# A change to a kernel

A Trainium2 kernel in raw Bass. Each change is traced through the code before it is run; then its result is given, and at the end why.

## The inputs

From the reference program:

~~~python
kernel_name = 'mk_vit_tower_d1_tok_img768_r4_dde462'
~~~

The reference program's inputs, by name, type and shape:

~~~text
x: float32 [2, 3, 64, 64]
L0_tok_ln_gamma: float32 [144]
L0_tok_ln_beta: float32 [144]
L0_tok_W: float32 [144, 192]
L0_tok_b: float32 [192]
L0_attn_W_attn: float32 [192, 576]
L0_attn_b_attn: float32 [576]
L0_attn_W_proj: float32 [192, 192]
L0_attn_b_proj: float32 [192]
L0_ffn_router_w: float32 [192, 4]
L0_ffn_router_b: float32 [4]
L0_ffn_w1: float32 [4, 192, 192]
L0_ffn_b1: float32 [4, 192]
L0_ffn_w2: float32 [4, 192, 192]
L0_ffn_b2: float32 [4, 192]
~~~

## The kernel

This version passes the check below. Parts that the changes do not touch are left out, as marked.

~~~python
import concourse.bass as bass
from concourse import mybir
from contextlib import ExitStack
def vit_tower(nc, x, tok_gamma, tok_beta, tok_w, tok_b, w_attn, b_attn, w_proj, b_proj,
              router_w, router_b, w1, b1, w2, b2, out):
    fp32 = mybir.dt.float32
    fp32r = mybir.dt.float32r
    bf16 = mybir.dt.bfloat16
    ALU = mybir.AluOpType
    ACT = mybir.ActivationFunctionType
    AX = mybir.AxisListType
    P = 128
    B, C, IMG, _ = x.shape
    PATCH = 4
    SHIFT = PATCH // 2
    G = IMG // PATCH
    ROWS = C * PATCH
    KINDS = 3
    FK = ROWS * PATCH
    F = KINDS * FK
    FB = F - P
    D = tok_w.shape[1]
    DB = D - P
    S = G * G
    TPB = S // P
    NT = B * TPB
    TOK = B * S
    H = 12
    HS = D // H
    HG = 4
    NG = H // HG
    UNITS = B * NG
    PAIRS = H // 2
    SLOT = 4 * HS
    NE, HID = router_w.shape[1], w1.shape[2]
    NH = NE * HID
    HC = NH // P
    TOK_EPS = 1e-5
# ... lines 39 to 46 stand in the diff
        def sb(name, shape, dt=fp32):
            return ctx.enter_context(nc.sbuf_tensor(name, shape, dt))
        def sem(name):
            return ctx.enter_context(nc.semaphore(name))
# ... lines 51 to 56 left out
        tokw_b = sb("tokw_b", [P, D])
# ... lines 58 to 75 stand in the diff
        b2_hi = sb("b2_hi", [P, D], fp32r)
        b2_lo = sb("b2_lo", [P, D], fp32r)
        ident = sb("ident", [P, P])
        ident_r = sb("ident_r", [P, P], fp32r)
# ... lines 80 to 86 stand in the diff
        first_wins = sb("first_wins", [P, TPB, NE])
        stats = sb("stats", [P, NT, 6])
# ... lines 89 to 107 stand in the diff
        onehot_t = sb("onehot_t", [P, TOK], fp32r)
        hidden = sb("hidden", [P, B, HC, S])
        skip = sb("skip", [P, NT, D])
        result = sb("result", [P, NT, D])
# ... lines 112 to 135 stand in the diff
            n = BIG.index(what)
            return n % 2, n // 2
        def small_use(what):
            w = 0 if what in SMALL[0] else 1
            return w, SMALL[w].index(what)
# ... lines 141 to 145 left out
        tokw_in, qkvw_in, projw_in, rw_in = sem("tokw_in"), sem("qkvw_in"), sem("projw_in"), sem("rw_in")
        projb_in, h_biased = sem("projb_in"), sem("h_biased")
        w1_in, w2_in, b2_in = sem("w1_in"), sem("w2_in"), sem("b2_in")
        gb_in = sem("gb_in")
        consts = sem("consts")
        idents = sem("idents")
        ones_set = sem("ones_set")
        ftb_full, ftb_done = sem("ftb_full"), sem("ftb_done")
        stats_done, aggr_done = sem("stats_done"), sem("aggr_done")
# ... lines 155 to 158 left out
        xn_done = sem("xn_done")
        ft_done = sem("ft_done")
        hi_done, lo_done = sem("hi_done"), sem("lo_done")
        turn_full = sem("turn_full")
        turned = [sem(f"turned{g}") for g in range(NG)]
        max_split = sem("max_split")
        maxt_done = sem("maxt_done")
# ... lines 166 to 178 stand in the diff
        xhi_done, xagain_done, xlo_done = sem("xhi_done"), sem("xagain_done"), sem("xlo_done")
# ... lines 180 to 185 left out
        big_full = [sem(f"big_full{i}") for i in range(2)]
        small_full = [sem(f"small_full{i}") for i in range(2)]
        h_in, h_out, logit_in, max_done = sem("h_in"), sem("h_out"), sem("logit_in"), sem("max_done")
        warm_set, recip_done, proj_zero = sem("warm_set"), sem("recip_done"), sem("proj_zero")
        block = ctx.enter_context(nc.Block())
        def qk_area(t):
            if t == NT - 1:
                return small[small_use(("qkv", t))[0]][:, 0:2 * D]
            return big[big_use(("qkv", t))[0]][:, 0:2 * D]
        def v_area(t):
# ... lines 196 to 201 stand in the diff
                return small_full[w], n + 1
# ... lines 203 to 209 left out
        def cols(t):
            return slice(P * t, P * t + P)
# ... lines 212 to 215 left out
        def load_chunks(queue, dst, rows, done, blocks=1):
            for c, p0, r0, r1 in ((0, 0, 0, P), (1, 0, P, D), (1, DB, P, D)):
                d = dst[p0:p0 + r1 - r0, c, :]
                if blocks > 1:
                    d = d.rearrange("d (e n) -> d e n", e=blocks)
                queue.dma_start(d, rows(slice(r0, r1))).then_inc(done, 16)
        @block.sync
        def _(sp):
# ... lines 224 to 230 left out
            sp.wait_ge(tokw_zero, 1)
            sp.dma_start(tokw_b[0:FB, :], planes[P // 16:]).then_inc(tokw_in, 16)
            sp.wait_ge(patches_done, 4)
# ... lines 234 to 247 stand in the diff
            sp.dma_start(w2_sb[:], w2.rearrange("e n d -> (e n) d").rearrange("(c p) d -> p c d", p=P))\
                .then_inc(w2_in, 16)
# ... lines 250 to 263 stand in the diff
                sp.wait_ge(result_done, t + 1)
                sp.dma_start(out[t // TPB, cols(t % TPB), :], result[:, t, :]).then_inc(out_done, 16)
            sp.wait_ge(out_done, 16 * NT)
        @block.gpsimd
        def _(pool):
            step = [0]
            def link(ins):
                step[0] += 1
                ins.then_inc(pool_step, 1)
                pool.wait_ge(pool_step, step[0])
# ... lines 274 to 276 left out
            nc.gpsimd.tensor_copy(ident_b[:], ident[:]).then_inc(idents, 1)
            link(nc.gpsimd.memset(minus_half[:], -0.5))
# ... lines 279 to 296 stand in the diff
            link(nc.gpsimd.memset(expert_rows[:], 0.0))
            ev = expert_rows[:].rearrange("e (f n) -> e f n", f=NE)
# ... lines 299 to 301 left out
            def rstds(t0, t1):
                n_rstd[0] += 1
                pool.wait_ge(var_done, n_rstd[0])
                nc.gpsimd.tensor_tensor(rstd[:, t0:t1], var_eps[:, t0:t1], minus_half[:, 0:t1 - t0], ALU.pow).then_inc(rstd_done, 1)
# ... lines 306 to 318 left out
            def bias_added(b):
                pool.wait_ge(projb_in, 16)
                pool.wait_ge(xn_done, NT + TPB * b + TPB)
                s = slice(TPB * b, TPB * b + TPB)
                nc.gpsimd.tensor_tensor(h[:, s, :], h[:, s, :], projb[:].unsqueeze(1).to_broadcast([P, TPB, D]),
# ... lines 324 to 346 stand in the diff
                    skips(n)
        @block.scalar
        def _(act):
# ... lines 350 to 370 left out
            def small_in(what):
                w, n = small_use(what)
                act.wait_ge(small_full[w], n + 1)
                return w
            def tok_turned(t):
# ... lines 376 to 381 stand in the diff
            def x_again(n, t0, t1):
                act.wait_ge(xhi_done, n)
                c = slice(P * t0, P * t1)
                nc.scalar.activation(xt[DB:, 3, c], xt[DB:, 1, c].bitcast(fp32), ACT.Copy)\
                    .then_inc(xagain_done, t1 - t0)
            def split_high(t):
# ... lines 388 to 393 left out
                nc.scalar.activation(halves[:, t % 2, 0:H, 1:3, :], q.unsqueeze(2).to_broadcast([P, H, 2, HS]),
                                     ACT.Copy).then_inc(hi_done, 1)
                nc.scalar.activation(halves[:, t % 2, H:2 * H, 1:4:2, :],
                                     k.unsqueeze(2).to_broadcast([P, H, 2, HS]), ACT.Copy).then_inc(hi_done, 1)
# ... lines 398 to 404 stand in the diff
                    if g == 0:
# ... lines 406 to 425 left out
            def gelu(n):
                b, c = n // (HC // 2), n % (HC // 2) * 2
                a, _ = big_use(("hidden", b))
                act.wait_ge(hidden_full, n + 1)
# ... lines 430 to 446 stand in the diff
                        act.wait_ge(ffn_rows_zero, 3)
# ... lines 448 to 461 stand in the diff
                    values_in(n)
                if stage == "turn":
                    turned_halves(n)
                if stage == "max_t":
                    max_rows(n)
# ... lines 467 to 477 stand in the diff
        def _(dve):
            step = [0]
            def link(ins):
                step[0] += 1
                ins.then_inc(dve_step, 1)
                dve.wait_ge(dve_step, step[0])
            def small_in(what):
                w, n = small_use(what)
                dve.wait_ge(small_full[w], n + 1)
                return w
            def big_in(what):
                a, n = big_use(what)
                dve.wait_ge(big_full[a], n + 1)
# ... lines 491 to 496 stand in the diff
            dve.wait_ge(idents, 1)
            nc.vector.tensor_copy(ident_r[:], ident[:]).then_inc(idents, 1)
            nc.vector.memset(projw[:], 0.0).then_inc(proj_zero, 1)
# ... lines 500 to 516 left out
            def variances(t0, t1, eps):
                ts = range(t0, t1)
                stats_of[0] += t1 - t0
                dve.wait_ge(stats_done, stats_of[0])
                for t in ts:
                    nc.vector.bn_aggr(mv[:, t, :], stats[:, t, :]).then_inc(aggr_done, 1)
                dve.wait_ge(aggr_done, stats_of[0])
                nc.vector.tensor_scalar(var_eps[:, t0:t1], mv[:, t0:t1, 1], eps, None,
                                        ALU.add).then_inc(var_done, 1)
# ... lines 526 to 529 left out
            def tok_rows(t):
                w, _ = small_use(("tok", t))
                return small[w][:, 0:D]
            def low_halves(lo, w, hi, c):
                rows = slice(0 if c == 0 else DB, P)
                return nc.vector.tensor_tensor(lo[rows, c, :], w[rows, c, :], hi[rows, c, :].bitcast(fp32),
                                               ALU.subtract)
            def x_low(o, n, t):
                dve.wait_ge(xhi_done, n)
                nc.vector.tensor_tensor(xt[:, 2, cols(t)], o[:, 0:P], xt[:, 0, cols(t)].bitcast(fp32),
                                        ALU.subtract).then_inc(xlo_done, 1)
                nc.vector.tensor_tensor(xt[0:DB, 1, cols(t)], o[DB:, P:2 * P], xt[DB:, 1, cols(t)].bitcast(fp32),
                                        ALU.subtract).then_inc(xlo_done, 1)
            def normalise(src, t0, t1, width):
                n_rstd[0] += 1
                dve.wait_ge(rstd_done, n_rstd[0])
                for t in range(t0, t1):
                    nc.vector.tensor_scalar(xn[:, t, 0:width], src(t), mv[:, t, 0:1], rstd[:, t:t + 1],
                                            ALU.subtract, ALU.mult).then_inc(xn_done, 1)
# ... lines 549 to 560 left out
            def maxima(u):
# ... lines 562 to 576 left out
                high, low = (max_parts[:, p, :, :, :, c].rearrange("p i n o -> p i o n") for c in range(2))
                link(nc.vector.tensor_copy(high, whole))
# ... lines 579 to 588 stand in the diff
                s = slice(TPB * b, TPB * b + TPB)
                nc.vector.tensor_tensor(h[:, s, :], small[w][:, 0:TPB * D].rearrange("p (t d) -> p t d", t=TPB),
                                        h[:, s, :], ALU.add).then_inc(h_out, 1)
# ... lines 592 to 594 left out
            def route(b):
# ... lines 596 to 612 left out
            def last_sum(t):
                w = small_in(("y", t))
# ... lines 615 to 624 stand in the diff
                                    ALU.subtract).then_inc(bias_split, 1)
            nc.vector.memset(xt[0:DB, 3, :].bitcast(fp32), 1.0).then_inc(ones_set, 1)
            def tok_turned(t):
                dve.wait_ge(gb_in, 16 * 4)
                dve.wait_ge(ones_set, 1)
# ... lines 630 to 635 stand in the diff
            for t in range(TPB):
                token_stats(t)
# ... lines 638 to 640 left out
            for stage, n in ORDER:
# ... lines 642 to 646 left out
                if stage == "tok" and n < TPB:
                    variances(n, n + 1, EPS)
                if (stage, n) == ("tok", TPB - 1):
# ... lines 650 to 655 stand in the diff
                    dve.wait_ge(h_in, TPB * (n + 1))
# ... lines 657 to 685 stand in the diff
                        low_halves(w1_lo, w1_sb, w1_hi, n).then_inc(weights_lo, 1)
# ... lines 687 to 695 left out
                if stage == "turn":
# ... lines 697 to 703 stand in the diff
                if stage == "route":
# ... lines 705 to 710 left out
        def _(pe):
# ... lines 712 to 723 stand in the diff
            def ready(what):
                w, n = small_use(what)
                if n:
                    pe.wait_ge(*read_by(SMALL[w][n - 1]))
                return w
            def big_ready(what):
                a, n = big_use(what)
                if n:
                    last = BIG[2 * (n - 1) + a]
                    pe.wait_ge(*read_by(last))
                    if last[0] == "qkv":
                        pe.wait_ge(v_done, last[1] + 1)
                    if last[0] == "turn":
                        pe.wait_ge(turned[1], last[1] + 1)
                        pe.wait_ge(turned[2], last[1] + 1)
                return a
            def mm(o, l, r, start=True, stop=True, **k):
                return nc.tensor.matmul(o, l, r, start=start, stop=stop, **k)
# ... lines 742 to 754 stand in the diff
            def rows_out(what, xa, xb, wa, wb, width):
                w = ready(what)
                t = what[1]
# ... lines 758 to 774 stand in the diff
                pe.wait_ge(lo_done, 2 * t + 2)
                pe.wait_ge(hi_done, 2 * t + 2)
                pe.wait_ge(slots_set, 3)
                for g in range(NG):
                    for i in range(4):
                        n = PAIRS * (i // 2) + 2 * g + i % 2
                        last = nc.tensor.transpose(
# ... lines 782 to 821 left out
            def shifted_scores(u):
# ... lines 823 to 828 left out
                for k0, j in ((P, 0), (P, 2), (0, 1), (0, 0), (0, 3), (0, 2), (P, 1), (P, 3)):
# ... lines 830 to 834 left out
                    last = mm(place(j, k0), qk(hd, 1, b, k0, k0 + P), qk(hd, 0, b, k0, S),
                              skip_group_check=True)
                    if (k0, j) == (P, 2):
                        last.then_inc(even_shifted, 1)
                last.then_inc(big_full[a], 1)
# ... lines 840 to 864 stand in the diff
                s = slice(S * b, S * b + S)
# ... lines 866 to 869 left out
            def mask_experts(n):
                b, c0 = n // (HC // 2), n % (HC // 2) * 2
# ... lines 872 to 894 left out
            keep_warm(START)
# ... lines 896 to 904 stand in the diff
                    pe.wait_ge(ftb_done, n + 1)
# ... lines 906 to 919 stand in the diff
                        ready(("v", n))
                    qkv(n, v_area(n), 2 * D, 3 * D).then_inc(v_ready(n)[0], 1)
# ... lines 922 to 928 stand in the diff
# ... lines 929 to 933 left out
                if stage == "proj":
# ... lines 935 to 950 stand in the diff
                            last = mm(o, xt[:, k, cols(TPB * n + i)], rws, start=(j == 0), stop=(j == 4))
                    last.then_inc(small_full[w], 1)
# ... lines 953 to 993 left out
~~~

## The check

Each version is built for the chip and then run in the instruction-level simulator with its race detector on. The run must end, and the outputs must be finite and agree with the reference within bounds. A version can fail by a data race, a semaphore race, a deadlock, NaN or inf, wrong values, a read of memory that it has not written, or a refusal by the build. The simulator fills memory that was never written with NaN and refuses most reads of bytes that still belong to an earlier tile. The race detector takes semaphore waits and drains, with what follows from them, as order. Queue order serves between TensorE's matmuls and transposes, except in the row-tile case below; on another engine it does not order a compute instruction's write after an earlier compute instruction's read, whatever the distance. It also counts as data races, when nothing orders them, two engines on one PSUM bank and 32-partition quadrant, reads included; two matmuls from different row tiles of one tiling mode into one bank and quadrant; and two Pool instructions in which different Q7 cores both read or both write the same 16 partitions, the cores being counted from each operand's start partition. A wait on an engine's compute instruction covers its earlier compute instructions. Most reads of SBUF or PSUM bytes last written under another tensor's name are refused, padding included.

## Change 1, to the kernel above

~~~diff
--- before.py
+++ after.py
@@ -39,8 +39,9 @@
     EPS = 1e-5
     SCALE = float(HS) ** -0.5
     MASKED = -1e30
-    START = 30
-    FILL = {("tok_t", 1): 2, ("tok", 1): 6}
+    START = 34
+    FILL = {("tok_t", 1): 2, ("tok", 1): 5}
+    PREFILL = {("max_t", 0): 3}
     OFF = float(2 ** 30)
     ctx = ExitStack()
     with ctx:
@@ -58,18 +59,16 @@
         gb_a = sb("gb_a", [P, 2])
         gb_b = sb("gb_b", [FB, 2])
         qkvw = sb("qkvw", [P, 2, 3 * D])
-        qkvw_hi = sb("qkvw_hi", [P, 2, 3 * D], fp32r)
-        qkvw_lo = sb("qkvw_lo", [P, 2, 3 * D], fp32r)
         rw = sb("rw", [P, 2, NE])
         rw_hi = sb("rw_hi", [P, 2, NE], fp32r)
         rw_lo = sb("rw_lo", [P, 2, NE], fp32r)
         w1_sb = sb("w1_sb", [P, 2, NH])
         w1_hi = sb("w1_hi", [P, 2, NH], fp32r)
         w1_lo = sb("w1_lo", [P, 2, NH], fp32r)
-        NB1, NB2 = 3 * D // DB, NH // DB
-        bias_in = sb("bias_in", [DB, NB1 + NB2 + 1])
-        bias_parts = sb("bias_parts", [DB, 2, NB1 + NB2 + 1], fp32r)
-        projw = sb("projw", [P, NG, TPB, D])
+        NB = NH // DB
+        bias_in = sb("bias_in", [DB, NB + 1])
+        bias_parts = sb("bias_parts", [DB, 2, NB + 1], fp32r)
+        projw = sb("projw", [P, 2, D])
         projb = sb("projb", [P, D])
         w2_sb = sb("w2_sb", [P, HC, D])
         b2_sb = sb("b2_sb", [NE, D])
@@ -80,7 +79,6 @@
         ident_b = sb("ident_b", [P, P], bf16)
         later = sb("later", [P, P], bf16)
         expert_rows = sb("expert_rows", [NE, NH])
-        ones = sb("ones", [P, TPB + 1, HS])
         warm = sb("warm", [P, 512], bf16)
         first_act = sb("first_act", [P, 1])
         minus_half = sb("minus_half", [P, TPB])
@@ -89,19 +87,23 @@
         mv = sb("mv", [P, NT, 2])
         var_eps = sb("var_eps", [P, NT])
         rstd = sb("rstd", [P, NT])
-        xn = sb("xn", [P, NT, D])
+        xn = sb("xn", [P, NT, 2 * P])
+        xf = sb("xf", [P, 2, TOK])
         xt = sb("xt", [P, 4, TOK], fp32r)
         ft_a = sb("ft_a", [P, TOK])
         ft_b = sb("ft_b", [P, TOK])
         h = sb("h", [P, NT, D])
         halves = sb("halves", [P, 2, 2 * H, 4, HS], fp32r)
         qk_t = sb("qk_t", [P, NG, 4, TOK], fp32r)
-        v_aug = sb("v_aug", [P, NT, 2 * H + 1, HS])
+        v_aug = sb("v_aug", [P, NT, H, 2, HS])
         neg_max = sb("neg_max", [P, 2, TPB, HG])
         max_parts = sb("max_parts", [P, 2, TPB, 2, 2, SLOT], fp32r)
         probs = sb("probs", [P, 2, HG * (S + P)])
-        recip = sb("recip", [P, 2, P])
-        ctx_t = sb("ctx_t", [P, B, NG, P])
+        QB = S // 32
+        ctx_q = sb("ctx_q", [P, 2, QB, 2, HS])
+        recip = sb("recip", [P, 2, QB])
+        ctx_n = sb("ctx_n", [P, 2, QB, 2, HS])
+        ctx_t = sb("ctx_t", [P, B, 2, S])
         best = sb("best", [P, NT])
         tie = sb("tie", [P, NT, NE])
         onehot = sb("onehot", [P, NT, NE])
@@ -112,24 +114,25 @@
         big = [ctx.enter_context(nc.psum_tensor(f"big{i}", [P, 3 * 512], fp32)) for i in range(2)]
         small = [ctx.enter_context(nc.psum_tensor(f"small{i}", [P, 512], fp32)) for i in range(2)]
         ORDER = [(stage, int(n)) for stage, n in (use.split() for use in (
-            "tok_t 0, tok_t 1, tok 0, tok 1, x2_t 0, x2_t 1, qkv 0, tok_t 2, tok_t 3, qkv 1, high 0, low 0,"
-            "tok 2, tok 3, v 0, low 1, weights 0, v 1, xn 1, turn 0, turn 1, x2_t 2, x2_t 3,"
-            "scores 0, high 1, qkv 2, low 2, v 2, max_t 0, scores 1, expo 0, qkv 3, low 3, max_t 1, turn 2,"
-            "scores 2, v 3, pv 0, turn 3, max_t 2, expo 1,"
-            "scores 3, expo 2, pv 1, max_t 3, scores 4, expo 3, pv 2, max_t 4,"
-            "scores 5, expo 4, proj 0, max_t 5, weights 1, norm 0, pv 3, weights 2, expo 5, pv 4, x3_t 0, pv 5,"
-            "route 0, hidden 0, onehot_t 0, proj 1, more 0, mask 0, mask 1, more 1, mask 2,"
+            "tok_t 0, tok_t 1, tok 0, tok 1, x2_t 0, x2_t 1, qkv 0, tok_t 2, qkv 1, low 0, v 0, low 1,"
+            "tok 2, tok 3, turn 0, xn 1, v 1, turn 1, scores 0, x2_t 2, x2_t 3, high 0, qkv 2, low 2, v 2,"
+            "max_t 0, scores 1, expo 0, qkv 3, low 3, max_t 1, turn 2,"
+            "scores 2, v 3, pv 0, turn 3, max_t 2, expo 1, high 1,"
+            "scores 3, expo 2, high 2, pv 1, max_t 3, scores 4, expo 3, pv 2, max_t 4,"
+            "scores 5, expo 4, proj 0, max_t 5, weights 0, norm 0, pv 3, weights 1, x3_t 0, weights 2, expo 5, pv 4,"
+            "route 0, hidden 0, pv 5, onehot_t 0, more 0, proj 1, mask 0, mask 1, more 1, mask 2,"
             "norm 1, y 0, x3_t 1, y 1, route 1, hidden 1, onehot_t 1,"
             "more 2, mask 3, mask 4, more 3, mask 5, y 2, y 3").split(","))]
-        BIG_STAGES = ("qkv", "turn", "scores", "expo", "x3_t", "hidden")
-        SMALL_STAGES = ("tok_t", "tok", "x2_t", "max_t", "pv", "proj", "route", "onehot_t", "y")
-        BIG = [use for use in ORDER if use[0] in BIG_STAGES and use != ("qkv", NT - 1)]
+        BIG_STAGES = ("qkv", "turn", "scores", "expo", "hidden")
+        SMALL_STAGES = ("tok", "x2_t", "max_t", "pv", "proj", "route", "onehot_t", "y")
+        BIG = [use for use in ORDER if (use[0] in BIG_STAGES and use != ("qkv", NT - 1)) or use == ("x3_t", 1)]
         def small_bank(use):
-            if use[0] in ("tok_t", "tok", "x2_t", "y"):
+            if use[0] in ("tok", "x2_t", "y") or use in (("tok_t", 0), ("tok_t", 1)):
                 return use[1] % 2
-            return int(use[0] == "pv" and use[1] not in (NG, UNITS - 1) or
-                       use in (("max_t", UNITS - 1), ("route", 0), ("onehot_t", 0), ("qkv", NT - 1)))
-        SMALL = [[use for use in ORDER if (use[0] in SMALL_STAGES or use in (("qkv", NT - 1), ("v", NT - 1)))
+            return int(use[0] == "pv" and use[1] < NG or
+                       use in (("max_t", UNITS - 1), ("x3_t", 0), ("route", 0), ("onehot_t", 0), ("qkv", NT - 1)))
+        SMALL = [[use for use in ORDER if (use[0] in SMALL_STAGES or use in
+                                           (("tok_t", 0), ("tok_t", 1), ("x3_t", 0), ("qkv", NT - 1), ("v", NT - 1)))
                   and small_bank(use) == w]
                  for w in range(2)]
         def big_use(what):
@@ -166,13 +169,14 @@
         slots_set = sem("slots_set")
         exp_done = sem("exp_done")
         causal_done = sem("causal_done")
-        pv_out = sem("pv_out")
+        pv_read, ctx_scaled, pv_out = sem("pv_read"), sem("ctx_scaled"), sem("pv_out")
         qk_full = sem("qk_full")
         hidden_full = sem("hidden_full")
         v_done = sem("v_done")
-        qkvw_hi_done, qkvw_lo_done = sem("qkvw_hi_done"), sem("qkvw_lo_done")
+        qkvw_zero, xn_tail, xf_done = sem("qkvw_zero"), sem("xn_tail"), sem("xf_done")
+        fta_full = sem("fta_full")
         weights_hi, weights_lo = sem("weights_hi"), sem("weights_lo")
-        bias_loaded, bias_split, bias_rows = sem("bias_loaded"), sem("bias_split"), sem("bias_rows")
+        bias_loaded, bias_split = sem("bias_loaded"), sem("bias_split")
         tokw_zero, rows_zero, ffn_rows_zero = sem("tokw_zero"), sem("rows_zero"), sem("ffn_rows_zero")
         bias_zero, bias_hi, expert_in = sem("bias_zero"), sem("bias_hi"), sem("expert_in")
         expert_set, rw_rows_in = sem("expert_set"), sem("rw_rows_in")
@@ -196,6 +200,23 @@
             if t == NT - 1:
                 return small[small_use(("v", t))[0]][:, 0:D]
             return big[big_use(("qkv", t))[0]][:, 512:512 + D]
+        def x3_area(b):
+            if b == 0:
+                w, _ = small_use(("x3_t", 0))
+                return [small[w][:, 2 * P * i:2 * P * i + 2 * P] for i in range(TPB)]
+            a, _ = big_use(("x3_t", b))
+            return [big[a][:, 512 * i:512 * i + 2 * P] for i in range(TPB)]
+        def x3_ready(b):
+            if b == 0:
+                w, n = small_use(("x3_t", 0))
+                return small_full[w], n + 1
+            a, n = big_use(("x3_t", b))
+            return big_full[a], n + 1
+        def xn_count(stage, n):
+            return {("tok_t", 0): 1, ("tok_t", 1): 2, ("x2_t", 0): 3, ("x2_t", 1): 4, ("tok_t", 2): 6,
+                    ("x2_t", 2): 7, ("x2_t", 3): 8}[stage, n]
+        def stats_count(n):
+            return n + (TPB if n < TPB else NT) + 1
         def qk_ready(t):
             if t == NT - 1:
                 w, n = small_use(("qkv", t))
@@ -234,14 +255,14 @@
             for t in (0, 2):
                 regroup(sp, t)
             sp.dma_start(tokw_b[FB:FB + 1, :], tok_b.rearrange("(a n) -> a n", a=1)).then_inc(tokw_in, 16)
-            load_chunks(sp, qkvw, lambda r: w_attn[r], qkvw_in)
+            sp.dma_start(qkvw[:, 0, :], w_attn[0:P]).then_inc(qkvw_in, 16)
+            sp.dma_start(qkvw[0:DB, 1, :], w_attn[P:D]).then_inc(qkvw_in, 16)
+            sp.wait_ge(qkvw_zero, 1)
+            sp.dma_start(qkvw[DB:DB + 1, 1, :], b_attn.rearrange("(a n) -> a n", a=1)).then_inc(qkvw_in, 16)
             w1_v = w1.rearrange("e d n -> d e n")
             load_chunks(sp, w1_sb, lambda r: w1_v[r], w1_in, NE)
             sp.wait_ge(bias_split, 1)
-            sp.wait_ge(rows_zero, 3)
-            for i in range(2):
-                sp.dma_start(qkvw_lo[NE + i:NE + i + 1, 1, :].bitcast(fp32),
-                             bias_parts[:, i, 0:NB1].bitcast(fp32)).then_inc(bias_rows, 16)
+            sp.wait_ge(rows_zero, 2)
             sp.dma_start(projb[:], b_proj.rearrange("(a n) -> a n", a=1).to_broadcast([P, D])).then_inc(projb_in, 16)
             load_chunks(sp, rw, lambda r: router_w[r], rw_in)
             sp.dma_start(b2_sb[:], b2).then_inc(b2_in, 16)
@@ -250,14 +271,14 @@
             sp.wait_ge(proj_zero, 1)
             heads = w_proj.rearrange("(g j d) n -> j d g n", g=NG, j=HG)
             for j in range(HG):
-                for i in range(TPB):
-                    p0 = HS * (TPB * j + i)
-                    sp.dma_start(projw[p0:p0 + HS, :, i, :], heads[j]).then_inc(projw_in, 16)
+                p0 = 2 * HS * j
+                sp.dma_start(projw[p0:p0 + HS, :, :], heads[j][:, 0:NG:2, :]).then_inc(projw_in, 16)
+                sp.dma_start(projw[p0 + HS:p0 + 2 * HS, 0, :], heads[j][:, 1, :]).then_inc(projw_in, 16)
             for i in range(2):
                 sp.dma_start(rw_lo[NE + i:NE + i + 1, 1, :].bitcast(fp32),
-                             bias_parts[0:NE, i, NB1 + NB2:].bitcast(fp32)).then_inc(rw_rows_in, 16)
+                             bias_parts[0:NE, i, NB:].bitcast(fp32)).then_inc(rw_rows_in, 16)
                 sp.dma_start(w1_lo[NE + i:NE + i + 1, 1, :].bitcast(fp32),
-                             bias_parts[:, i, NB1:NB1 + NB2].bitcast(fp32)).then_inc(expert_in, 16)
+                             bias_parts[:, i, 0:NB].bitcast(fp32)).then_inc(expert_in, 16)
             sp.wait_ge(expert_set, 1)
             sp.dma_start(w1_lo[0:NE, 1, :].bitcast(fp32), expert_rows[:]).then_inc(expert_in, 16)
             for t in range(NT):
@@ -279,18 +300,14 @@
             link(nc.gpsimd.memset(later[:], 0.0))
             nc.gpsimd.affine_select(out=later[:], in_=later[:], compare_op=ALU.is_ge, fill=MASKED,
                                     base=0, pattern=[[-1, P]], channel_multiplier=1).then_inc(consts, 1)
-            link(nc.gpsimd.memset(ones[:], 0.0))
-            nc.gpsimd.memset(ones[:, 1, :], 1.0).then_inc(consts, 1)
             for e in range(NE):
                 link(nc.gpsimd.memset(first_wins[:, :, e:e + 1], float(NE - e)))
             nc.gpsimd.memset(bias_in[:], 0.0).then_inc(bias_zero, 1)
             pool.wait_ge(bias_zero, 1)
             with nc.allow_non_contiguous_dma(reason="small vectors"):
-                pool.dma_start(bias_in[:, 0:NB1], b_attn.rearrange("(p c) -> p c", c=NB1)).then_inc(bias_loaded, 16)
-                pool.dma_start(bias_in[:, NB1:NB1 + NB2],
-                               b1.rearrange("e n -> (e n)").rearrange("(p c) -> p c", c=NB2)).then_inc(bias_loaded, 16)
-                pool.dma_start(bias_in[0:NE, NB1 + NB2:], router_b.rearrange("(p c) -> p c", c=1))\
-                    .then_inc(bias_loaded, 16)
+                pool.dma_start(bias_in[:, 0:NB],
+                               b1.rearrange("e n -> (e n)").rearrange("(p c) -> p c", c=NB)).then_inc(bias_loaded, 16)
+                pool.dma_start(bias_in[0:NE, NB:], router_b.rearrange("(p c) -> p c", c=1)).then_inc(bias_loaded, 16)
             pool.wait_ge(patches_done, 4)
             regroup(pool, 3)
             nc.gpsimd.memset(max_parts[:].bitcast(fp32), 0.0).then_inc(consts, 1)
@@ -324,23 +341,22 @@
                                         ALU.add).then_inc(h_biased, 1)
             for t in range(TPB):
                 rstds(t, t + 1)
-            rstds(TPB, NT)
             for stage, n in ORDER:
                 if stage == "expo":
                     causal(n)
                 if stage == "tok" and n < TPB:
                     rstds(n, n + 1)
-                if (stage, n) == ("tok", NT - 1):
+                if (stage, n) in (("tok", TPB - 1), ("tok", NT - 1)):
                     rstds(TPB, NT)
-                if (stage, n) == ("tok_t", 3):
-                    pool.wait_ge(xhi_done, TPB)
+                if (stage, n) == ("x2_t", 1):
+                    pool.wait_ge(xf_done, TPB)
                     plain = halves[:].bitcast(fp32)
                     nc.gpsimd.memset(plain[:, :, 0:H, 0, :], 0.0).then_inc(slots_set, 1)
                     nc.gpsimd.memset(plain[:, :, H:2 * H, 0, 2:HS], 0.0).then_inc(slots_set, 1)
                     nc.gpsimd.memset(plain[:, :, H:2 * H, 0, 0:2], 1.0).then_inc(slots_set, 1)
                     bias_added(0)
                 if (stage, n) == ("scores", 0):
-                    pool.wait_ge(xlo_done, NT)
+                    pool.wait_ge(xf_done, NT)
                     bias_added(1)
                 if stage == "proj":
                     rstds(TPB * n, TPB * n + TPB)
@@ -376,6 +392,10 @@
                 w = small_in(("tok_t", t))
                 nc.scalar.activation(ft_a[:, cols(t)], small[w][:, 0:P], ACT.Identity, bias=gb_a[:, 1:2],
                                      scale=gb_a[:, 0:1]).then_inc(ft_done, 1)
+            def tok_pair_turned():
+                act.wait_ge(fta_full, 2)
+                nc.scalar.activation(ft_a[:, S:2 * S], big[1][:, P:3 * P], ACT.Identity, bias=gb_a[:, 1:2],
+                                     scale=gb_a[:, 0:1]).then_inc(ft_done, 2)
             def x_high(o, t):
                 nc.scalar.activation(xt[:, 0:2, cols(t)], o.rearrange("p (c q) -> p c q", c=2), ACT.Copy)\
                     .then_inc(xhi_done, 1)
@@ -398,7 +418,7 @@
             def values_in(t):
                 act.wait_ge(*v_ready(t))
                 v = v_area(t).rearrange("p (n d) -> p n d", n=H)
-                nc.scalar.activation(v_aug[:, t, 1:2 * H:2, :], v, ACT.Copy).then_inc(v_done, 1)
+                nc.scalar.activation(v_aug[:, t, :, 0, :], v, ACT.Copy).then_inc(v_done, 1)
             def turned_halves(t):
                 a, m = big_use(("turn", t))
                 for g in (0, 2):
@@ -430,17 +450,18 @@
                 nc.scalar.activation(hidden[:, b, c:c + 2, :],
                                      big[a][:, S * c:S * (c + 2)].rearrange("p (c q) -> p c q", c=2),
                                      ACT.Gelu).then_inc(hidden_done, 1)
-            def qkvw_high(c):
-                nc.scalar.activation(qkvw_hi[:, c, :], qkvw[:, c, :], ACT.Copy).then_inc(qkvw_hi_done, 1)
             act.wait_ge(gb_in, 16 * 4)
             act.wait_ge(ones_set, 2)
             for stage, n in ORDER:
-                if stage == "tok_t":
+                if stage == "tok_t" and n < TPB:
                     tok_turned(n)
+                if (stage, n) == ("tok_t", TPB):
+                    tok_pair_turned()
                 if stage == "high":
-                    act.wait_ge(w1_in, 16 * 3)
-                    nc.scalar.activation(w1_hi[:, n, :], w1_sb[:, n, :], ACT.Copy).then_inc(weights_hi, 1)
-                    if n == 1:
+                    if n < 2:
+                        act.wait_ge(w1_in, 16 * 3)
+                        nc.scalar.activation(w1_hi[:, n, :], w1_sb[:, n, :], ACT.Copy).then_inc(weights_hi, 1)
+                    else:
                         act.wait_ge(rw_in, 16 * 3)
                         nc.scalar.activation(rw_hi[:], rw[:], ACT.Copy).then_inc(weights_hi, 1)
                         act.wait_ge(b2_in, 16)
@@ -448,14 +469,12 @@
                         nc.scalar.activation(b2_hi[0:NE, :], b2_sb[:], ACT.Copy).then_inc(weights_hi, 1)
                 if stage == "tok":
                     w = small_in(("tok", n))
-                    act.wait_ge(stats_done, NT + n + 1)
+                    act.wait_ge(stats_done, stats_count(n))
                     nc.scalar.activation(h[:, n, :], small[w][:, 0:D], ACT.Copy).then_inc(h_in, 1)
-                    if n < TPB:
-                        act.wait_ge(qkvw_in, 16 * 3)
-                        qkvw_high(n)
                 if stage == "x2_t":
-                    x_high(small[small_in(("x2_t", n))][:, 0:2 * P], n)
-                    x_again(n + 1, n, n + 1)
+                    w = small_in(("x2_t", n))
+                    nc.scalar.activation(xf[:, :, cols(n)], small[w][:, 0:2 * P].rearrange("p (c q) -> p c q", c=2),
+                                         ACT.Copy).then_inc(xf_done, 1)
                 if stage == "qkv":
                     split_high(n)
                 if stage == "v":
@@ -467,11 +486,10 @@
                 if stage == "expo":
                     exps(n)
                 if stage == "x3_t":
-                    a, m = big_use(("x3_t", n))
-                    act.wait_ge(big_full[a], m + 1)
-                    for i in range(TPB):
-                        x_high(big[a][:, 512 * i:512 * i + 2 * P], TPB * n + i)
-                    x_again(NT + TPB * (n + 1), TPB * n, TPB * n + TPB)
+                    act.wait_ge(*x3_ready(n))
+                    for i, o in enumerate(x3_area(n)):
+                        x_high(o, TPB * n + i)
+                    x_again(TPB * (n + 1), TPB * n, TPB * n + TPB)
                 if stage == "mask":
                     gelu(n)
         @block.vector
@@ -491,6 +509,7 @@
                 return a
             nc.vector.memset(warm[:], 0.0).then_inc(warm_set, 1)
             nc.vector.memset(tokw_b[:], 0.0).then_inc(tokw_zero, 1)
+            nc.vector.memset(qkvw[DB:, 1, :], 0.0).then_inc(qkvw_zero, 1)
             nc.vector.memset(first_up[:, :, 0:SHIFT, :], 0.0).then_inc(zero_in, 1)
             nc.vector.memset(patches[:, 0, 2 * FK:3 * FK], 0.0).then_inc(pad_done, 1)
             nc.vector.memset(ft_b[:], 1.0).then_inc(ones_set, 1)
@@ -579,10 +598,19 @@
                 nc.vector.tensor_tensor(low, whole, high.bitcast(fp32), ALU.subtract).then_inc(max_split, 1)
             def context(u):
                 w = small_in(("pv", u))
-                nc.vector.reciprocal(recip[:, u % 2, :], small[w][:, P:2 * P]).then_inc(recip_done, 1)
+                p, pair, half = u % 2, u % NG // 2, u % NG % 2
+                nc.vector.transpose(ctx_q[:, p, :, :, :].rearrange("p n o d -> p (n o d)"), small[w][:, 0:S])\
+                    .then_inc(pv_read, 1)
+                dve.wait_ge(pv_read, u + 1)
+                nc.vector.reciprocal(recip[:, p, :], ctx_q[:, p, :, 1, 0]).then_inc(recip_done, 1)
                 dve.wait_ge(recip_done, u + 1)
-                nc.vector.tensor_tensor(ctx_t[:, u // NG, u % NG, :], small[w][:, 0:P], recip[:, u % 2, :],
-                                        ALU.mult).then_inc(pv_out, 1)
+                nc.vector.tensor_tensor(ctx_n[:, pair, :, half, :], ctx_q[:, p, :, 0, :],
+                                        recip[:, p, :].unsqueeze(2).to_broadcast([P, QB, HS]),
+                                        ALU.mult).then_inc(ctx_scaled, 1)
+                if u % NG > 0:
+                    dve.wait_ge(ctx_scaled, u + 1)
+                    nc.vector.transpose(ctx_t[:, u // NG, pair, :],
+                                        ctx_n[:, pair, :, :, :].rearrange("p n o d -> p (n o d)")).then_inc(pv_out, 1)
             def attention_out(b):
                 w = small_in(("proj", b))
                 dve.wait_ge(h_biased, b + 1)
@@ -615,10 +643,12 @@
                 dve.wait_ge(skip_done, t // TPB + 1)
                 nc.vector.tensor_tensor(result[:, t, :], small[w][:, 0:D], skip[:, t, :],
                                         ALU.add).then_inc(result_done, 1)
-            nc.vector.memset(v_aug[:, :, 0:2 * H + 1:2, :], 0.0).then_inc(ones_set, 1)
-            nc.vector.memset(qkvw_lo[0:DB, 1, :].bitcast(fp32), 0.0).then_inc(rows_zero, 1)
+            nc.vector.memset(v_aug[:, :, :, 1, :], 1.0).then_inc(ones_set, 1)
+            link(nc.vector.memset(ctx_n[:, 1, :, 1, :], 0.0))
+            nc.vector.memset(xn[:, :, D:D + 1], 1.0).then_inc(xn_tail, 1)
+            nc.vector.memset(xn[:, :, D + 1:], 0.0).then_inc(xn_tail, 1)
             nc.vector.memset(rw_lo[0:DB, 1, :].bitcast(fp32), 0.0).then_inc(rows_zero, 1)
-            dve.wait_ge(bias_loaded, 16 * 3)
+            dve.wait_ge(bias_loaded, 16 * 2)
             nc.vector.tensor_copy(bias_parts[:, 0, :], bias_in[:]).then_inc(bias_hi, 1)
             dve.wait_ge(bias_hi, 1)
             nc.vector.tensor_tensor(bias_parts[:, 1, :], bias_in[:], bias_parts[:, 0, :].bitcast(fp32),
@@ -630,6 +660,10 @@
                 dve.wait_ge(ftb_full, t + 1)
                 nc.vector.tensor_scalar(ft_b[0:FB, cols(t)], big[1][0:FB, 512 * (t % 2):512 * (t % 2) + P],
                                         gb_b[:, 0:1], gb_b[:, 1:2], ALU.mult, ALU.add).then_inc(ftb_done, 1)
+            def tok_pair_turned():
+                dve.wait_ge(ftb_full, NT)
+                nc.vector.tensor_scalar(ft_b[0:FB, S:2 * S], big[1][0:FB, 512 + P:512 + 3 * P],
+                                        gb_b[:, 0:1], gb_b[:, 1:2], ALU.mult, ALU.add).then_inc(ftb_done, 2)
             def token_stats(t):
                 dve.wait_ge(tokens_in[t], 16)
                 nc.vector.bn_stats(stats[:, t, :], tokens[:, t, :]).then_inc(stats_done, 1)
@@ -650,6 +684,10 @@
                     for t in range(TPB):
                         dve.wait_ge(h_in, t + 1)
                         normalise(tok_rows, t, t + 1, D)
+                    for t in range(TPB, NT):
+                        token_stats(t)
+                    variances(TPB, NT, TOK_EPS)
+                    normalise(token_rows, TPB, NT, F)
                 if (stage, n) == ("tok", NT - 1):
                     variances(TPB, NT, EPS)
                 if stage == "xn":
@@ -657,29 +695,15 @@
                     normalise(h_rows, TPB * n, TPB * n + TPB, D)
                 if stage == "proj":
                     variances(TPB * n, TPB * n + TPB, EPS)
-                if stage == "tok_t":
+                if stage == "tok_t" and n < TPB:
                     tok_turned(n)
-                if (stage, n) == ("tok_t", 1):
-                    for t in range(TPB, NT):
-                        token_stats(t)
-                    variances(TPB, NT, TOK_EPS)
-                if (stage, n) == ("tok", 0):
-                    normalise(token_rows, TPB, NT, F)
+                if (stage, n) == ("tok_t", TPB):
+                    tok_pair_turned()
                 if stage == "norm":
                     normalise(h_rows, TPB * n, TPB * n + TPB, D)
-                if stage == "x2_t":
-                    w, _ = small_use(("x2_t", n))
-                    x_low(small[w], n + 1, n)
-                if (stage, n) == ("tok", 1):
-                    dve.wait_ge(qkvw_hi_done, 1)
-                    low_halves(qkvw_lo, qkvw, qkvw_hi, 0).then_inc(qkvw_lo_done, 1)
-                if (stage, n) == ("x2_t", 1):
-                    dve.wait_ge(qkvw_hi_done, 2)
-                    low_halves(qkvw_lo, qkvw, qkvw_hi, 1).then_inc(qkvw_lo_done, 1)
                 if stage == "x3_t":
-                    a, _ = big_use(("x3_t", n))
-                    for i in range(TPB):
-                        x_low(big[a][:, 512 * i:512 * i + 2 * P], NT + TPB * n + i + 1, TPB * n + i)
+                    for i, o in enumerate(x3_area(n)):
+                        x_low(o, TPB * n + i + 1, TPB * n + i)
                 if stage == "weights":
                     if n < 2:
                         dve.wait_ge(weights_hi, n + 1)
@@ -697,7 +721,7 @@
                     turned_halves(n)
                 if stage == "scores":
                     if n == 0:
-                        dve.wait_ge(consts, 3)
+                        dve.wait_ge(consts, 2)
                     maxima(n)
                 if stage == "pv":
                     context(n)
@@ -712,12 +736,12 @@
             def read_by(what):
                 stage, n = what
                 return {
-                    "tok_t": (ft_done, n + 1), "tok": (h_in, n + 1), "x2_t": (xlo_done, 2 * n + 2),
+                    "tok_t": (ft_done, n + 1), "tok": (h_in, n + 1), "x2_t": (xf_done, n + 1),
                     "qkv": (lo_done, 2 * n + 2), "turn": (turned[0], n + 1),
                     "scores": (max_done, 2 * n + 2), "max_t": (maxt_done, 2 * n + 2),
-                    "expo": (exp_done, n + 1), "pv": (pv_out, n + 1),
+                    "expo": (exp_done, n + 1), "pv": (pv_read, n + 1),
                     "proj": (h_out, n + 1),
-                    "x3_t": (xlo_done, 2 * NT + 2 * TPB * (n + 1)), "route": (logit_in, n + 1),
+                    "x3_t": (xlo_done, 2 * TPB * (n + 1)), "route": (logit_in, n + 1),
                     "onehot_t": (onehott_done, 2 * n + 2), "hidden": (hidden_done, HC // 2 * (n + 1)),
                     "y": (result_done, n + 1), "v": (v_done, n + 1),
                 }[stage]
@@ -742,13 +766,18 @@
             def turn_tokens(t):
                 w = ready(("tok_t", t))
                 nc.tensor.transpose(small[w][:, 0:P], xn[:, t, 0:P], ident[:]).then_inc(small_full[w], 1)
-                if t >= 2:
-                    pe.wait_ge(ftb_done, t - 1)
                 nc.tensor.transpose(big[1][0:FB, 512 * (t % 2):512 * (t % 2) + P], xn[:, t, P:F], ident[:])\
                     .then_inc(ftb_full, 1)
-            def turn_rows(o, t):
+            def turn_token_pair():
+                pe.wait_ge(ftb_done, TPB)
+                for t in range(TPB, NT):
+                    o = P * (t - 1)
+                    nc.tensor.transpose(big[1][:, o:o + P], xn[:, t, 0:P], ident[:]).then_inc(fta_full, 1)
+                    nc.tensor.transpose(big[1][0:FB, 512 + o:512 + o + P], xn[:, t, P:F], ident[:])\
+                        .then_inc(ftb_full, 1)
+            def turn_rows(o, t, c):
                 nc.tensor.transpose(o[:, 0:P], xn[:, t, 0:P], ident[:])
-                return nc.tensor.transpose(o[:, P:2 * P], xn[:, t, D - P:D], ident[:])
+                return nc.tensor.transpose(o[:, P:2 * P], xn[:, t, c:c + P], ident[:])
             def products(c0, c1, w_hi, w_lo):
                 return [(k, w[:, c, c0:c1]) for k, c, w in
                         ((0, 0, w_hi), (0, 0, w_lo), (2, 0, w_hi), (1, 1, w_hi), (3, 1, w_lo))]
@@ -758,17 +787,8 @@
                 mm(small[w][:, 0:width], xa[:, cols(t)], wa, stop=False)
                 mm(small[w][:, 0:width], xb[:, cols(t)], wb, start=False).then_inc(small_full[w], 1)
             def qkv(t, o, c0, c1):
-                for n, (k, w) in enumerate(products(c0, c1, qkvw_hi, qkvw_lo)):
-                    if t == 0 and n == 1:
-                        pe.wait_ge(qkvw_lo_done, 1)
-                    if n == 2:
-                        pe.wait_ge(xlo_done, 2 * t + 2)
-                    if t == 0 and n == 4:
-                        pe.wait_ge(qkvw_lo_done, 2)
-                        pe.wait_ge(bias_rows, 16 * 2)
-                    if n == 4:
-                        pe.wait_ge(xagain_done, t + 1)
-                    last = mm(o, xt[:, k, cols(t)], w, start=(n == 0), stop=(n == 4))
+                for c in range(2):
+                    last = mm(o, xf[:, c, cols(t)], qkvw[:, c, c0:c1], start=(c == 0), stop=(c == 1))
                 return last
             def turn_halves(t):
                 a = big_ready(("turn", t))
@@ -840,25 +860,22 @@
             def values(u):
                 w = ready(("pv", u))
                 b, g = u // NG, u % NG
-                for of_ones in (0, 1):
-                    for k, i in ((0, 0), (0, 1), (1, 1)):
-                        if not of_ones:
-                            pe.wait_ge(causal_done, 2 * u + k + 1)
-                        for j in range(HG):
-                            n = 2 * (j % 2) + j // 2
-                            c = S * n + P * i if k == 0 else HG * S + P * n
-                            v = ones[:, 1 - i:3 - i, :] if of_ones else \
-                                v_aug[:, TPB * b + k, 2 * (HG * g + j) + 1 - i:2 * (HG * g + j) + 3 - i, :]
-                            last = mm(small[w][32 * j:32 * j + 32, P * of_ones:P * of_ones + P],
-                                      v.rearrange("p s d -> p (s d)"), probs[:, u % 2, c:c + P],
-                                      start=(i == 0), stop=(k == 1), skip_group_check=True)
+                for k in range(TPB):
+                    pe.wait_ge(causal_done, 2 * u + k + 1)
+                    for j in range(HG):
+                        n = 2 * (j % 2) + j // 2
+                        c = S * n if k == 0 else HG * S + P * n
+                        last = mm(small[w][32 * j:32 * j + 32, P * k:S],
+                                  v_aug[:, TPB * b + k, HG * g + j, :, :].rearrange("p s d -> p (s d)"),
+                                  probs[:, u % 2, c:c + S - P * k], start=(k == 0), stop=(k == 1), skip_group_check=True)
                 last.then_inc(small_full[w], 1)
             def project(b):
                 w = ready(("proj", b))
-                pe.wait_ge(pv_out, NG * (b + 1))
-                for g in range(NG):
-                    last = mm(small[w][:, 0:TPB * D], ctx_t[:, b, g, :],
-                              projw[:, g, :, :].rearrange("p i n -> p (i n)"), start=(g == 0), stop=(g == NG - 1))
+                pe.wait_ge(pv_out, 2 * (b + 1))
+                for t in range(TPB):
+                    for pair in range(2):
+                        last = mm(small[w][:, D * t:D * t + D], ctx_t[:, b, pair, cols(t)], projw[:, pair, :],
+                                  start=(pair == 0), stop=(pair == 1))
                 last.then_inc(small_full[w], 1)
             def hidden_in(b, chunks):
                 a, _ = big_use(("hidden", b))
@@ -896,9 +913,16 @@
             pe.wait_ge(idents, 2)
             pe.wait_ge(ones_set, 2)
             for stage, n in ORDER:
+                if (stage, n) in PREFILL:
+                    w = ready((stage, n))
+                    for i in range(PREFILL[stage, n]):
+                        mm(small[w][:, :], warm[:, 0:P], warm[:])
                 if stage == "tok_t":
-                    pe.wait_ge(xn_done, n + 1)
-                    turn_tokens(n)
+                    pe.wait_ge(xn_done, xn_count(stage, n))
+                    if n < TPB:
+                        turn_tokens(n)
+                    else:
+                        turn_token_pair()
                 if stage == "tok":
                     pe.wait_ge(tokw_in, 16 * 3)
                     pe.wait_ge(ft_done, n + 1)
@@ -906,14 +930,16 @@
                     rows_out(("tok", n), ft_a, ft_b, tokw_a[:], tokw_b[:], D)
                 if stage == "x2_t":
                     w = ready(("x2_t", n))
-                    pe.wait_ge(xn_done, NT + n + 1)
-                    turn_rows(small[w], n).then_inc(small_full[w], 1)
+                    pe.wait_ge(xn_tail, 2)
+                    pe.wait_ge(xn_done, xn_count(stage, n))
+                    turn_rows(small[w], n, P).then_inc(small_full[w], 1)
                 if stage == "qkv":
-                    pe.wait_ge(qkvw_hi_done, 2)
+                    pe.wait_ge(qkvw_in, 16 * 3)
                     (ready if n == NT - 1 else big_ready)(("qkv", n))
                     if n == 1:
                         pe.wait_ge(ftb_done, NT)
-                    pe.wait_ge(xhi_done, n + 1)
+                        pe.wait_ge(ft_done, NT)
+                    pe.wait_ge(xf_done, n + 1)
                     qkv(n, qk_area(n), 0, 2 * D).then_inc(qk_ready(n)[0], 1)
                 if stage == "v":
                     if n == NT - 1:
@@ -922,7 +948,7 @@
                 if stage == "turn":
                     turn_halves(n)
                 if stage == "scores":
-                    pe.wait_ge(consts, 3)
+                    pe.wait_ge(consts, 2)
                     pe.wait_ge(ones_set, 3)
                     scores(n)
                 if stage == "max_t":
@@ -935,16 +961,20 @@
                     pe.wait_ge(projw_in, 16 * TPB * HG)
                     project(n)
                 if stage == "x3_t":
-                    a = big_ready(("x3_t", n))
+                    if n == 0:
+                        ready(("x3_t", n))
+                    else:
+                        big_ready(("x3_t", n))
                     pe.wait_ge(xn_done, 2 * NT + TPB * (n + 1))
-                    turn_rows(big[a], TPB * n)
-                    turn_rows(big[a][:, 512:], TPB * n + 1).then_inc(big_full[a], 1)
+                    for i, o in enumerate(x3_area(n)):
+                        last = turn_rows(o, TPB * n + i, D - P)
+                    last.then_inc(x3_ready(n)[0], 1)
                 if stage == "route":
                     w = ready(("route", n))
                     pe.wait_ge(weights_lo, 4)
                     pe.wait_ge(rw_rows_in, 16 * 2)
-                    pe.wait_ge(xlo_done, 2 * NT + 2 * TPB * (n + 1))
-                    pe.wait_ge(xagain_done, NT + TPB * (n + 1))
+                    pe.wait_ge(xlo_done, 2 * TPB * (n + 1))
+                    pe.wait_ge(xagain_done, TPB * (n + 1))
                     for i in range(TPB):
                         o = small[w][:, NE * i:NE * i + NE]
                         for j, (k, rws) in enumerate(products(0, NE, rw_hi, rw_lo)):
~~~

### Trace

1. Hunks in order.
 - START, FILL and PREFILL alter the warm-up matmuls.
 - `qkvw_hi`/`qkvw_lo` go, and the bias buffers shrink to `NB + 1` columns. `projw` becomes `[P, 2, D]` and `ones` goes.
 - `xn` widens to 256 columns. `xf`, `ctx_q`, `ctx_n` are new; `v_aug`, `recip`, `ctx_t` are reshaped.
 - ORDER, BIG and SMALL change: `tok_t 2` covers a pair in `big[1]`, and `x3_t 0` moves into a `small` bank.
 - Semaphores: `pv_read`, `ctx_scaled`, `qkvw_zero`, `xn_tail`, `xf_done`, `fta_full` are added. The `qkvw_*_done` pair and `bias_rows` go.
 - Helpers `x3_area`, `x3_ready`, `xn_count`, `stats_count` are new. DMA, Pool, Activation, Vector and PE code follow them.

2. Sizes. UNITS = 6 and four token tiles give B=2, NG=3, TPB=2, NT=4, S=256, D=192, DB=64, HS=16, F=144, FB=16, QB=8. Each `small` tensor is `[P, 512]` fp32, 2048 bytes per partition, which is exactly one PSUM bank. Each `big` spans three banks.

3. QKV bias row. Does `qkvw[64, 1]` get its bias after the zeroing? `memset(qkvw[DB:, 1, :], 0.0)` increments `qkvw_zero`, and the DMA to row 64 waits for it. Three DMAs give 48, and PE waits 16 * 3. On the other operand, `xn[:, :, D:D + 1]` is 1.0 and the rest 0, covered by `xn_tail` 2. Transposing columns 128:256 puts the ones in row 64 of `xf[:, 1]`. The contraction matches.

4. Counts of `xn_done`. Vector normalises tokens 0 and 1 (1, 2). At `tok 1` it normalises the tok rows 0 and 1 (3, 4), then tokens 2 and 3 (5, 6). At `xn 1` it reaches 7 and 8. `xn_count` returns 1, 2, 3, 4, 6, 7, 8, in agreement. Statistics arrive as 1, 2 (tokens), 3, 4 (tok 0, 1), 5, 6 (tokens 2, 3), 7, 8; `stats_count` gives 3, 4, 7, 8. The statistics line itself for stage `tok` is left out.

5. Pool against Vector. Is the `rstds` order equal to the `variances` order? Pool runs t0, t1, tok 0, tok 1, then `rstds(TPB, NT)` at `("tok", TPB - 1)`, and again at `tok 3`. Vector's variances have the same order. `bias_added(0)` waits for `xn_done` 6, which needs that earlier `rstds`, already issued by Pool. No cycle appears.

6. Token pair in `big[1]`. For t=2 the offset is 128 and for t=3 it is 256. Columns 128:384 are in bank 0; columns 640:896 are in bank 1. PE waits for `ftb_done` 2 first. Activation reads bank 0 after `fta_full` 2, and Vector reads bank 1 after `ftb_full` 4, so the readers stay in different banks. `qkv 1`, the next `big[1]` use, waits for both `ftb_done` and `ft_done` at 4. That is closed.

7. PV and context. With k=0 the matmul covers columns 0:256 with `start`; with k=1 it adds to 128:256. Four column tiles write distinct quadrants. After the 32×32 block transpose, `ctx_q[32j+r, n, o, d]` holds row 16o+d of query 32n+r, and o=1 holds the sums. Scaling and transposing back puts d and `half` on partition 32j+16·half+d, as the `projw` DMAs place heads. Eight DMAs give 128, the awaited `16 * TPB * HG`.

8. Reuse in `context`. Unit 2 overwrites `ctx_q[:, 0]`, read by unit 0's multiply; unit 1's wait for `ctx_scaled` 2 covers that read. Unit 3 overwrites `ctx_n` pair 0, read by unit 1's transpose; unit 2's wait for `pv_read` 3 is on a later Vector instruction and covers it. Unit 5 writes pair 1 after unit 3's `pv_read` wait covers unit 2's transpose. `pv_out` counts 2 per image, and `project` waits `2 * (b + 1)`.

9. PREFILL. Before `max_t 0`, `ready` waits for `x2_t 2` in bank 0 by `xf_done` 3. The three matmuls are on PE, as is the later `max_t`, so queue order serves.

10. Constants and bias. With `ones` gone, the printed Pool increments of `consts` are 2, and the printed waits are 2. `bias_loaded` has two DMAs and a wait of 32. The printed `rows_zero` sites lose one, and the wait falls from 3 to 2; a remaining site is left out.

11. `x3_t 0`. `small_bank` puts it in `small[1]`, and `x3_area(0)` returns `small[1][:, 0:256]` and `small[1][:, 256:512]`, both in one bank. Previously, `512 * i` gave each token tile its own bank. Activation executes:
 `for i, o in enumerate(x3_area(n)): x_high(o, TPB * n + i)`
 The first call reads columns 0:256 and raises `xhi_done` to 1. The second reads columns 256:512 and raises it to 2, with no wait between them.

12. Can Vector touch that bank during the second Activation read? Its loop calls `x_low(o, TPB * n + i + 1, TPB * n + i)`, so i=0 has `dve.wait_ge(xhi_done, 1)`. Both `tensor_tensor` instructions then read PSUM operands: `o[:, 0:P]` over all partitions and `o[DB:, P:2 * P]` over partitions 64 to 127. Value 1 says only that the first Activation read is done. The second covers all 128 partitions of the same bank and is free to run at that time. Only i=1 waits for 2.

13. Does something else order them? Vector's stages just before are `norm 0`, `pv 3`, `weights 1`. Those need `weights_hi`, the PV result or h, none of which follows from the second `x_high`. Activation does not wait for `xlo_done` between its two reads. The Trainium skill's PSUM page counts two engines reading the same bank and quadrant as a collision, disjoint columns included. Nothing orders this pair.

14. `x3_t 1` uses `big[0]` with 512-column spacing, so its tiles stay in separate banks. The route waits (`xlo_done` 4 and 8, `xagain_done` 2 and 4) match the new counts.

15. Weighing. The wiring, counts and arithmetic of the rest hold on the printed lines, and no build refusal shows up. The one fault is `x3_t 0`: Activation's read of columns 256:512 and Vector's read of columns 0:256 in one bank are unordered on every schedule. The forecast is a report of a data race through a PSUM bank conflict.

Verdict before the run: it fails with a data race (chance of passing: 5 in 100).

### Result

The version failed with a data race.

~~~text
PsumBankConflict: PSUM bank conflict (core 0): DVE READ(small1) and the earlier Activation READ(small1) both use PSUM bank 7, partitions 0-31, and nothing orders them: the earlier instruction is Activation instruction #66 and engine DVE is only synchronized with Activation instructions through #65.
Prior Instruction I-310 : ACT Activation out=[dt.float32r@xt_set+128:[[2048, 128], [512, 2], [1, 128]]] in=[dt.float32@small1_set+256:[[512, 128], [1, 256]], 0, 1, 0] func=ActivationFunctionType.Copy  update:S[xhi_done]++1
Current Instruction I-553 : DVE TensorTensor wait:S[xhi_done]>=1 out=[dt.float32r@xt_set+1024:[[2048, 128], [1, 128]]] in=[dt.float32@small1_set:[[512, 128], [1, 128]], dt.float32@xt_set:[[2048, 128], [1, 128]]] op=AluOpType.subtract  update:S[xlo_done]++1
~~~

## Trying a fix

Steps 11 to 13 found this. I-310 is Activation's read of `small1` from column 256, instruction #66. I-553 is Vector's first `x_low`, whose `xhi_done` >= 1 reaches only #65. Vector has to wait for both `x_high` reads before its first one.

~~~diff
--- before.py
+++ after.py
@@ -704,5 +704,5 @@
                 if stage == "x3_t":
                     for i, o in enumerate(x3_area(n)):
-                        x_low(o, TPB * n + i + 1, TPB * n + i)
+                        x_low(o, TPB * (n + 1), TPB * n + i)
                 if stage == "weights":
                     if n < 2:
~~~

For `x3_t 0` both calls now wait for `xhi_done` 2, and for `x3_t 1` for 4, so every Activation read precedes Vector's. `x_high` waits for no `xlo_done`, so no cycle arises, and no increment changes. `route 0`, the next user of `small[1]`, still waits for `xlo_done` 4. The remaining risk is a fault in the later stages that the first report hid, such as in left-out lines of `route` or `hidden`. Chance of passing: 85 in 100.

The patched version passed the check.

The run confirms that a wait for both `x_high` calls ends the conflict in the simulator, and no second fault shows; the patched version was not run on a chip. The patch cures the fault and keeps the rest of the change. For `x3_t 1` it adds more order than needed: its tiles lie in separate banks, so the overlap of Vector's first tile with Activation's second is given up there. Vector's wait for both `x_high` calls is not the only order that would do: Activation's second read could instead wait for `xlo_done` 2, after Vector's first two reads, with the old waits in Vector kept (not run). No other printed place needs mending.

## Why change 1 failed

Two engines that read one PSUM bank and quadrant need an order between them, even at disjoint columns. The rule comes from the message and from the Trainium skill's PSUM page, which measured ScalarE and VectorE reads colliding that way, with an error and wrong data. A chip run would meet that collision if the reads overlap in time (not run). Before the change, `512 * i` in `big[a]` gave each tile its own bank.

The trace in hindsight. The forecast was right, and by the real cause. Steps 11 to 13 decided it, and they hold.

Recounted, `x3_t 1` does fall to `big[0]`, `max_t 0` does follow `x2_t 2` in `small[0]`, and the eight `projw` DMAs give 128.

Step 4 leaned on a statistics line that is left out, and step 10 on a `rows_zero` site that is left out. The patched version keeps the code of steps 3 to 10, so its pass settles those doubts for the simulator.

To carry over. When a tile group moves from a multi-bank PSUM tensor into one bank, recheck each per-tile semaphore between two engines that access it: any two accesses from different engines to one bank and 32-partition quadrant, reads included and even at disjoint columns, need an order, in either direction.
